# A change to a kernel

A Trainium2 kernel in Tile for eight cores. Each change is traced through the code before it is run; then its result is given, and at the end why.

## The inputs

From the reference program:

~~~python
kernel_name = 'mk_flamingo_gated_d1_seqx_r4_a6f72b'
~~~

The reference program's inputs, by name, type and shape, before any split over the cores:

~~~text
x: bfloat16 [4, 512, 512]
ctx_512: bfloat16 [4, 512, 128]
g_xattn: bfloat16 [1]
g_ffn: bfloat16 [1]
L0_xattn_W_k: bfloat16 [128, 128]
L0_xattn_b_k: bfloat16 [128]
L0_xattn_ln_gamma: bfloat16 [512]
L0_xattn_ln_beta: bfloat16 [512]
L0_ffn_gate_weight: bfloat16 [8, 512]
L0_ffn_w_gate: bfloat16 [8, 352, 512]
L0_ffn_w_up: bfloat16 [8, 352, 512]
L0_ffn_w_down: bfloat16 [8, 512, 352]
L0_ffn_sw_gate: bfloat16 [704, 512]
L0_ffn_sw_up: bfloat16 [704, 512]
L0_ffn_sw_down: bfloat16 [512, 704]
~~~

## The kernel

This version passes the check below.

~~~python
from concourse import bass, mybir
from concourse.libnrt import (
    PhysicalAddress,
    get_dma_mask_from_physical,
    logical_to_physical_core_id,
)
F32 = mybir.dt.float32
BF = mybir.dt.bfloat16
I32 = mybir.dt.int32
ALU = mybir.AluOpType
ACTF = mybir.ActivationFunctionType
AX = mybir.AxisListType
C8 = ("core_a", "core_b", "hbm")
E, CAP = 8, 128
FT = (128, 128, 96)
S512 = 512 ** -0.5
def input_shard_spec():
    return {
        "x": (("core_a", "core_b"), "hbm", None),
        "ctx_512": (("core_a", "core_b"), None, None),
        "L0_ffn_w_gate": (C8, None, None),
        "L0_ffn_w_up": (C8, None, None),
        "L0_ffn_w_down": (C8, None, None),
        "L0_ffn_sw_gate": ("hbm", ("core_a", "core_b")),
        "L0_ffn_sw_up": ("hbm", ("core_a", "core_b")),
        "L0_ffn_sw_down": (("core_a", "core_b"), "hbm"),
    }
def flat(ap):
    n = len(ap.shape) - 1
    names = " ".join("abcd"[:n])
    return ap.rearrange(f"p {names} -> p ({names})") if n > 1 else ap
def flat8(ap):
    n = len(ap.shape) - 2
    names = " ".join("abcd"[:n])
    return ap.rearrange(f"p r {names} -> p r ({names})") if n > 1 else ap
def kernel(tc, ins, outs):
    with tc.sbuf_pool(name="sb", bufs=1) as sb, tc.psum_pool(name="pm", bufs=1) as pmm, tc.manual_schedule():
        body(tc, ins, outs[0], sb, pmm)
def body(tc, ins, out, sb, pmm):
    nc = tc.nc
    V, S, G, PE, SP = nc.vector, nc.scalar, nc.gpsimd, nc.tensor, nc.sync
    def tile(shape, dt, name):
        return sb.tile(shape, dt, name=name)
    mm = [pmm.tile([128, 512], F32, name=f"mm{i}") for i in range(5)]
    tw = pmm.tile([128, 512], F32, name="tw")
    acc = [pmm.tile([128, 512], F32, name=f"acc{i}") for i in range(2)]
    turn = [0]
    def bank():
        turn[0] += 1
        return mm[turn[0] % 5]
    def bf(t):
        return t[:].bitcast(BF)
    x_sb = tile([128, 2, 512], BF, "x_sb")
    ctx_sb = tile([128, 4, 128], BF, "ctx_sb")
    w_sb = tile([128, 128], BF, "w_sb")
    gam = tile([128, 512], BF, "gam")
    bet = tile([128, 512], BF, "bet")
    gx = tile([128, 2], BF, "gx")
    gw_sb = tile([8, 512], BF, "gw_sb")
    sg_sb = tile([88, 4, 128], BF, "sg_sb")
    su_sb = tile([88, 4, 128], BF, "su_sb")
    sd_sb = tile([128, 352], BF, "sd_sb")
    wg_sb = tile([128, 3, 512], BF, "wg_sb")
    wu_sb = tile([128, 3, 512], BF, "wu_sb")
    wd_sb = tile([128, 4, 352], BF, "wd_sb")
    SP.dma_start(out=x_sb[:], in_=ins["x"][0].rearrange("(i p) h -> p i h", p=128))
    S.dma_start(out=ctx_sb[:], in_=ins["ctx_512"][0].rearrange("(p m) c -> p m c", m=4))
    SP.dma_start(out=sg_sb[:], in_=ins["L0_ffn_sw_gate"].rearrange("(p m) h -> p m h", m=4))
    SP.dma_start(out=su_sb[:], in_=ins["L0_ffn_sw_up"].rearrange("(p m) h -> p m h", m=4))
    SP.dma_start(out=sd_sb[:], in_=ins["L0_ffn_sw_down"][:, :])
    for m in range(3):
        for dst, nm in ((wg_sb, "L0_ffn_w_gate"), (wu_sb, "L0_ffn_w_up")):
            SP.dma_start(out=dst[0:FT[m], m, :], in_=ins[nm][0, 128 * m:128 * m + FT[m], :])
    SP.dma_start(out=wd_sb[:], in_=ins["L0_ffn_w_down"][0].rearrange("(c p) f -> p c f", p=128))
    ident = tile([128, 128], BF, "ident")
    onesm = tile([128, 128], BF, "onesm")
    ones1 = tile([128, 128], BF, "ones1")
    nhalf = tile([128, 1], F32, "nhalf")
    warm = tile([128, 1], F32, "warm")
    utri = tile([128, 128], BF, "utri")
    iota = tile([128, 512], F32, "iota")
    iotab = tile([128, CAP], BF, "iotab")
    iotah = tile([128, 512], mybir.dt.float16, "iotah")
    gT = tile([128, 3, E * CAP], BF, "gT")
    yT = tile([128, 4, 512 + CAP], BF, "yT")
    xs = tile([128, 4, E * CAP], BF, "xs")
    mSS = tile([128, 1088], BF, "mSS")
    mS = mSS[:, 0:704].rearrange("p (q f) -> p q f", q=2)
    mSD = mSS[:, 704:1088]
    mG = [tile([128, 4, 2, fm], BF, f"mG{m}") for m, fm in enumerate(FT)]
    mD = [tile([128, 384], BF, f"mD{h}") for h in range(4)]
    aSS = tile([128, 8, 1088], BF, "aSS")
    aGt = [tile([128, 64 * fm + 128 - fm], BF, f"aG{m}") for m, fm in enumerate(FT)]
    aG = [t[:, 0:64 * fm].rearrange("p (r f) -> p r f", r=8) for t, fm in zip(aGt, FT)]
    aD = [tile([128, 8, 3, 128], BF, f"aD{h}") for h in range(4)]
    o_sb = tile([128, 2, 2, 256], BF, "o_sb")
    o_all = tile([128, 2, 8, 2, 256], BF, "o_all")
    V.memset(ident[:], 0.0)
    V.memset(nhalf[:], -0.5)
    V.memset(onesm[:], 1.0 / 512)
    V.memset(ones1[:], 1.0)
    V.memset(acc[0][96:128, 128:192], 0.0)
    V.memset(aGt[2][:, 64 * 96:], 0.0)
    for t in mm:
        V.memset(t[:], 0.0)
    S.activation(warm[:], nhalf[:], ACTF.Exp)
    G.affine_select(out=ident[:], in_=ident[:], compare_op=ALU.not_equal, fill=1.0, base=0,
                    pattern=[[-1, 128]], channel_multiplier=1)
    G.dma_start(out=w_sb[:], in_=ins["L0_xattn_W_k"][:, :])
    G.dma_start(out=gx[:, 0:1], in_=ins["g_xattn"][:].unsqueeze(0).to_broadcast([128, 1]))
    G.dma_start(out=gx[:, 1:2], in_=ins["g_ffn"][:].unsqueeze(0).to_broadcast([128, 1]))
    G.dma_start(out=gam[:], in_=ins["L0_xattn_ln_gamma"][:].unsqueeze(0).to_broadcast([128, 512]))
    G.dma_start(out=bet[:], in_=ins["L0_xattn_ln_beta"][:].unsqueeze(0).to_broadcast([128, 512]))
    G.dma_start(out=gw_sb[:], in_=ins["L0_ffn_gate_weight"][:, :])
    G.affine_select(out=utri[:], in_=ones1[:], compare_op=ALU.is_gt, fill=0.0, base=0,
                    pattern=[[1, 128]], channel_multiplier=-1)
    G.iota(iota[:], pattern=[[1, 512]], base=0, channel_multiplier=0, allow_small_or_imprecise_dtypes=True)
    G.tensor_copy(iotab[:], iota[:, 0:CAP])
    G.tensor_copy(iotah[:], iota[:])
    nbet = tile([128, 512], BF, "nbet")
    ngam = tile([128, 512], BF, "ngam")
    G.tensor_scalar(ngam[:], gam[:], -1.0, None, ALU.mult)
    pieces = [(mSS[:], aSS[:])] + [(flat(mG[m][:]), aG[m]) for m in range(3)] + \
        [(mD[h][:], flat8(aD[h][:])) for h in range(4)]
    with tc.collective(replica_groups=[list(range(8))], shared_outs=[a for _, a in pieces] + [o_all[:]],
                       sems=len(pieces) + 2) as cc:
        def gather(n):
            m_, a_ = pieces[n]
            inc = cc.remote_dma_broadcast_einops(a_, m_, remote_sem=cc.sems[n], repeat="R p f -> S p R f")
            cc.wait_inc(cc.sems[n], inc, acquire=[a_])
        for _ in range(20):
            PE.matmul(acc[1][:, 0:128], onesm[:], ones1[:], start=True, stop=True)
        xT = tile([128, 4, 256], BF, "xT")
        p_x = bf(bank())
        xv = x_sb[:].rearrange("p i (q m) -> p i m q", m=4)
        def x_T(ms):
            for m in ms:
                for i in range(2):
                    PE.transpose(p_x[:, m * 256 + i * 128:m * 256 + i * 128 + 128], xv[:, i, m, :], ident[:])
            S.copy(xT[:, ms[0]:ms[0] + 2, :].rearrange("p a b -> p (a b)"), p_x[:, ms[0] * 256:ms[0] * 256 + 512])
        x_T((0, 1))
        p_mean = bank()
        for m in range(4):
            PE.matmul(p_mean[:, 0:128], onesm[:], ctx_sb[:, m, :], start=(m == 0), stop=(m == 3))
        for m in range(4):
            PE.matmul(p_mean[:, 128:129], ctx_sb[:, m, :], onesm[:, 0:1], start=(m == 0), stop=(m == 3))
        x_T((2, 3))
        cmean = tile([128, 129], F32, "cmean")
        V.tensor_copy(cmean[:], p_mean[:, 0:129])
        ctxc = tile([128, 4, 128], BF, "ctxc")
        V.tensor_tensor(ctxc[:], ctx_sb[:], cmean[:, 0:128].unsqueeze(1).to_broadcast([128, 4, 128]), ALU.subtract)
        p_c = bf(bank())
        for m in range(4):
            PE.transpose(p_c[:, m * 128:(m + 1) * 128], ctx_sb[:, m, :], ident[:])
        ctxcT = tile([128, 512], BF, "ctxcT")
        V.tensor_scalar(ctxcT[:].rearrange("c (p m) -> c m p", m=4), p_c[:, 0:512].rearrange("c (m p) -> c m p", m=4),
                        cmean[:, 128:129], None, ALU.subtract)
        p_a = bank()
        PE.matmul(p_a[:, 0:128], w_sb[:], w_sb[:], start=True, stop=True)
        a_sb = tile([128, 128], BF, "a_sb")
        S.copy(a_sb[:], p_a[:, 0:128])
        p = bf(tw)
        for q, t in enumerate((sg_sb, su_sb)):
            for m in range(4):
                o = q * 352 + m * 88
                PE.transpose(p[:, o:o + 88], t[:, m, :], ident[0:88, 0:88])
        S.copy(mS.rearrange("c q (p m) -> c q m p", m=4), p[:, 0:704].rearrange("c (q m p) -> c q m p", q=2, m=4))
        p_u = bank()
        for m in range(4):
            PE.matmul(p_u[:, 0:256], ctxc[:, m, :], xT[:, m, :], start=(m == 0), stop=(m == 3))
        uT = tile([128, 256], BF, "uT")
        S.copy(uT[:], p_u[:, 0:256])
        p_ac = bank()
        PE.matmul(p_ac[:], a_sb[:], ctxcT[:], start=True, stop=True)
        acT = tile([128, 512], BF, "acT")
        V.tensor_copy(acT[:], p_ac[:])
        p = bf(acc[0])
        for m, fm in enumerate(FT):
            PE.transpose(p[0:fm, m * 128:(m + 1) * 128], sd_sb[:, 128 * m:128 * m + fm], ident[:])
        S.copy(mSD, p[:, 0:384])
        gather(0)
        G.tensor_scalar(nbet[:], bet[:], -1.0, None, ALU.mult)
        def gate_up_T(m, t):
            fm = FT[m]
            p = bf(t)
            for k in range(4):
                for q, w in enumerate((wg_sb, wu_sb)):
                    o = (k * 2 + q) * fm
                    PE.transpose(p[:, o:o + fm], w[0:fm, m, k * 128:(k + 1) * 128], ident[0:fm, 0:fm])
            return flat(mG[m][:]), p[:, 0:8 * fm]
        def down_T(h, t):
            p = bf(t)
            for m, fm in enumerate(FT):
                PE.transpose(p[0:fm, m * 128:(m + 1) * 128], wd_sb[:, h, 128 * m:128 * m + fm], ident[:])
            return mD[h][:], p[:, 0:384]
        tg = tile([128, 2], F32, "tg")
        S.activation(tg[:], gx[:], ACTF.Tanh)
        tgx, tgf = tg[:, 0:1], tg[:, 1:2]
        p_s = [bank(), bank()]
        for i in range(2):
            PE.matmul(p_s[i][:], uT[:, i * 128:(i + 1) * 128], acT[:], start=True, stop=True)
        dst0, src0 = gate_up_T(0, acc[1])
        epsb, m2, nb = [], [], []
        mvs = []
        for i in range(2):
            st = tile([128, 6], F32, f"st{i}")
            mv = tile([128, 2], F32, f"mv{i}")
            V.bn_stats(st[:], x_sb[:, i, :])
            V.bn_aggr(mv[:], st[:])
            mvs.append(mv)
        for i in range(2):
            eb = tile([128, 1], F32, f"epsb{i}")
            V.tensor_scalar(eb[:], mvs[i][:, 1:2], 1e-5, 512e-6, ALU.add, ALU.mult)
            epsb.append(eb)
        r, ssq = [], []
        for i in range(2):
            q_ = tile([128, 1], F32, f"ssq{i}")
            S.activation(xs[:, i, 0:512], p_s[i][:], ACTF.Square, scale=S512, accum_out=q_[:])
            ssq.append(q_)
        S.copy(dst0, src0)
        dst1, src1 = gate_up_T(1, tw)
        dst2, src2 = gate_up_T(2, acc[0])
        for i in range(2):
            v = tile([128, 1], F32, f"v{i}")
            V.tensor_scalar(v[:], ssq[i][:], epsb[i][:], None, ALU.add)
            r_ = tile([128, 1], F32, f"r{i}")
            G.tensor_tensor(r_[:], v[:], nhalf[:], ALU.pow)
            r.append(r_)
        S.copy(dst1, src1)
        S.copy(dst2, src2)
        for n in range(1, 4):
            gather(n)
        G.memset(gT[96:128, 2, :], 0.0)
        for h in range(4):
            G.memset(yT[:, h, :], 0.0)
        dD = [down_T(h, (acc[1], tw, acc[0], acc[1])[h]) for h in range(3)]
        S.copy(*dD[0])
        S.copy(*dD[1])
        zt = [tile([128, 512], F32, f"zt{i}") for i in range(2)]
        ex = [tile([128, 512], F32, f"ex{i}") for i in range(2)]
        x2 = tile([128, 2, 512], F32, "x2")
        xhi = tile([128, 2, 512], BF, "xhi")
        xlo = tile([128, 2, 512], BF, "xlo")
        xhT = tile([128, 4, 256], BF, "xhT")
        xlT = tile([128, 4, 256], BF, "xlT")
        nmx, sm, rs, var, r2, nm = [], [], [], [], [], []
        for i in range(2):
            V.scalar_tensor_tensor(zt[i][:], p_s[i][:], r[i][:], ngam[:], ALU.mult, ALU.mult)
            mx = tile([128, 1], F32, f"mx{i}")
            V.tensor_tensor_reduce(zt[i][:], zt[i][:], nbet[:], 1.0, 3.0e38, ALU.add, ALU.min, mx[:])
            nmx.append(mx)
        for i in range(2):
            a = tile([128, 1], F32, f"m2{i}")
            V.scalar_tensor_tensor(a[:], tgx, 1.0 / 512, mvs[i][:, 0:1], ALU.mult, ALU.add)
            b = tile([128, 1], F32, f"nb{i}")
            V.tensor_scalar(b[:], a[:], -S512, None, ALU.mult)
            m2.append(a)
            nb.append(b)
        for i in range(2):
            s_ = tile([128, 1], F32, f"sm{i}")
            S.activation(ex[i][:], zt[i][:], ACTF.Exp, scale=-1.0, bias=nmx[i][:], accum_out=s_[:])
            sm.append(s_)
        dD.append(down_T(3, acc[1]))
        S.copy(*dD[2])
        S.copy(*dD[3])
        for i in range(2):
            q_ = tile([128, 1], F32, f"rs{i}")
            V.reciprocal(q_[:], sm[i][:])
            V.tensor_mul(q_[:], q_[:], tgx)
            V.scalar_tensor_tensor(x2[:, i, :], ex[i][:], q_[:], x_sb[:, i, :], ALU.mult, ALU.add)
        for i in range(2):
            q_ = tile([128, 1], F32, f"var{i}")
            S.activation(xs[:, 2 + i, 0:512], x2[:, i, :], ACTF.Square, scale=S512, bias=nb[i][:], accum_out=q_[:])
            var.append(q_)
        p_w = bank()
        def spin(n):
            for _ in range(n):
                PE.matmul(p_w[:], a_sb[:], acT[:], start=True, stop=True)
        spin(12)
        for i in range(2):
            v = tile([128, 1], F32, f"vv{i}")
            V.tensor_scalar_add(v[:], var[i][:], 1e-5)
            q_ = tile([128, 1], F32, f"r2{i}")
            G.tensor_tensor(q_[:], v[:], nhalf[:], ALU.pow)
            r2.append(q_)
        for h in range(4):
            gather(4 + h)
        S.activation(warm[:], var[1][:], ACTF.Silu)
        gs = tile([128, 6, 256], BF, "gs")
        aSv = aSS[:, :, 0:704].rearrange("p r (q f) -> p r q f", q=2)
        aSDv = aSS[:, :, 704:1088].rearrange("p (c s) (t h) -> p s t c h", s=2, t=3)
        sl = [tile([128, 512], BF, f"sl{i}") for i in range(2)]
        nsl = [0]
        def silu(pg, rows):
            nsl[0] ^= 1
            o = sl[nsl[0]][0:rows, 0:pg.shape[1]]
            S.activation(o, pg[0:rows, :], ACTF.Silu)
            return o
        def shared(ft, i):
            n = FT[ft]
            b = bank()
            for q in range(2):
                for half in range(2):
                    o = q * 256 + half * 128
                    for k in range(4):
                        PE.matmul(b[0:n, o:o + 128], aSv[:, 2 * k + half, q, ft * 128:ft * 128 + n],
                                  xhT[:, k, i * 128:(i + 1) * 128], start=(k == 0), stop=(k == 3))
            s_ = silu(b[:, 0:256], n)
            return lambda: V.tensor_tensor(gs[0:n, 2 * ft:2 * ft + 2, i * 128:(i + 1) * 128],
                                           s_.rearrange("p (a b) -> p a b", a=2),
                                           b[0:n, 256:512].rearrange("p (a b) -> p a b", a=2), ALU.mult)
        p_h = [bf(bank()), bf(bank())]
        def xhi_T(i):
            for k in range(4):
                PE.transpose(p_h[i][:, k * 128:(k + 1) * 128], xhi[:, i, k * 128:(k + 1) * 128], ident[:])
        def xh_evac(i):
            V.tensor_copy(xhT[:, :, i * 128:(i + 1) * 128], p_h[i][:, 0:512].rearrange("p (k t) -> p k t", k=4))
        for i in range(2):
            V.tensor_scalar(xhi[:, i, :], x2[:, i, :], m2[i][:], r2[i][:], ALU.subtract, ALU.mult)
            q_ = tile([128, 1], F32, f"nm{i}")
            V.scalar_tensor_tensor(q_[:], m2[i][:], -1.0, r2[i][:], ALU.mult, ALU.mult)
            nm.append(q_)
            S.activation(ex[i][:], x2[:, i, :], ACTF.Identity, scale=r2[i][:], bias=nm[i][:])
        xhi_T(0)
        spin(2)
        xh_evac(0)
        mul00 = shared(0, 0)
        xhi_T(1)
        xh_evac(1)
        V.tensor_tensor(xlo[:, 0, :], ex[0][:], xhi[:, 0, :], ALU.subtract)
        V.tensor_tensor(xlo[:, 1, :], ex[1][:], xhi[:, 1, :], ALU.subtract)
        mul00()
        mul10 = shared(1, 0)
        p_l = bf(bank())
        for i in range(2):
            for k in range(4):
                PE.transpose(p_l[:, i * 512 + k * 128:i * 512 + (k + 1) * 128], xlo[:, i, k * 128:(k + 1) * 128], ident[:])
        for i in range(2):
            S.copy(xlT[:, :, i * 128:(i + 1) * 128], p_l[:, i * 512:(i + 1) * 512].rearrange("p (k t) -> p k t", k=4))
        mul10()
        gwT = tile([128, 4, 8], BF, "gwT")
        p = bf(tw)
        for k in range(4):
            PE.transpose(p[:, 1024 - 32 + k * 8:1024 - 32 + (k + 1) * 8], gw_sb[:, k * 128:(k + 1) * 128], ident[0:8, 0:8])
        V.tensor_copy(flat(gwT[:]), p[:, 1024 - 32:1024])
        mul20 = shared(2, 0)
        mul20()
        for i in range(2):
            for n, src in enumerate((xhT, xlT)):
                for k in range(4):
                    PE.matmul(tw[:, i * 8:i * 8 + 8], src[:, k, i * 128:(i + 1) * 128], gwT[:, k, :],
                              start=(n == 0 and k == 0), stop=(n == 1 and k == 3))
        mul01 = shared(0, 1)
        iota8 = iota[:, 0:8].unsqueeze(1).to_broadcast([128, 2, 8])
        lg = tile([128, 2, 8], F32, "lg")
        V.tensor_copy(flat(lg[:]), tw[:, 0:16])
        m8 = tile([128, 2, 8], F32, "m8")
        i8 = tile([128, 2, 8], mybir.dt.uint32, "i8")
        for i in range(2):
            V.max_with_indices(out_max=m8[:, i, :], out_indices=i8[:, i, :], in_=lg[:, i, :])
        dd = tile([128, 2, 8], F32, "dd")
        V.tensor_tensor(dd[:], m8[:], m8[:, :, 0:1].to_broadcast([128, 2, 8]), ALU.subtract)
        th = tile([128, 2, 8], F32, "th")
        S.activation(flat(th[:]), flat(dd[:]), ACTF.Tanh, scale=0.5)
        i8f = tile([128, 2, 8], F32, "i8f")
        V.tensor_copy(i8f[:], i8[:])
        es = tile([128, 2, 2, 8], F32, "es")
        ls = tile([128, 2, 2, 8], F32, "ls")
        for s in range(2):
            V.tensor_tensor(es[:, s], iota8, i8f[:, :, s:s + 1].to_broadcast([128, 2, 8]), ALU.is_equal)
            V.tensor_tensor(ls[:, s], iota8, i8f[:, :, s:s + 1].to_broadcast([128, 2, 8]), ALU.is_gt)
        mx2 = tile([128, 2, 2, 8], BF, "mx2")
        V.tensor_tensor(mx2[:, :, 0, :], es[:, 0], es[:, 1], ALU.add)
        V.tensor_tensor(mx2[:, :, 1, :], ls[:, 0], ls[:, 1], ALU.add)
        mul01()
        mul11 = shared(1, 1)
        el = tile([128, 2, 8], F32, "el")
        hm = tile([128, 2, 8], F32, "hm")
        V.tensor_scalar_add(el[:], th[:], 1.0)
        V.tensor_scalar(hm[:], th[:], -1.0, 1.0, ALU.mult, ALU.add)
        V.reciprocal(hm[:], hm[:])
        V.tensor_mul(el[:], el[:], hm[:])
        z8 = tile([128, 2], F32, "z8")
        V.tensor_reduce(z8[:], el[:], AX.X, ALU.add)
        den = tile([128, 2], F32, "den")
        V.scalar_tensor_tensor(den[:], z8[:], 1e-20, el[:, :, 1], ALU.mult, ALU.add)
        V.tensor_scalar_add(den[:], den[:], 1.0)
        wv = tile([128, 2, 2], F32, "wv")
        V.reciprocal(wv[:, 0, :], den[:])
        V.tensor_mul(wv[:, 1, :], wv[:, 0, :], el[:, :, 1])
        p_pos = tw[:, 64:96]
        PE.matmul(p_pos[:, 0:8], utri[:], mx2[:, 0, 0, :], start=True, stop=True)
        PE.matmul(p_pos[:, 8:16], ones1[:], mx2[:, 0, 0, :], start=True, stop=False)
        PE.matmul(p_pos[:, 8:16], utri[:], mx2[:, 1, 0, :], start=False, stop=True)
        for i in range(2):
            PE.matmul(p_pos[:, 16:32], ones1[:], mx2[:, i].rearrange("p a b -> p (a b)"),
                      start=(i == 0), stop=(i == 1))
        mul11()
        mul21 = shared(2, 1)
        tab = tile([1, 16], I32, "tab")
        V.tensor_scalar(tab[:, 0:8], p_pos[0:1, 16:24], 1.0, float(CAP), ALU.max, ALU.min)
        V.tensor_copy(tab[:, 8:16], p_pos[0:1, 24:32])
        pos = tile([128, 32], F32, "pos")
        V.tensor_copy(pos[:], p_pos)
        pv = pos[:, 0:16].rearrange("p (i e) -> p i e", i=2)
        pm1 = tile([128, 2, 8], F32, "pm1")
        V.scalar_tensor_tensor(pm1[:], pv, 1.0, mx2[:, :, 0, :], ALU.add, ALU.mult)
        pmb = tile([128, 2, 8], BF, "pmb")
        V.tensor_scalar_add(pmb[:], pm1[:], -1.0)
        P = tile([128, 2, 8, CAP], BF, "P")
        mul21()
        for i in range(2):
            V.tensor_tensor(P[:, i], iotab[:].unsqueeze(1).to_broadcast([128, 8, CAP]),
                            pmb[:, i, :].unsqueeze(2).to_broadcast([128, 8, CAP]), ALU.is_equal)
        for i in range(2):
            for t in range(6):
                n = FT[t // 2]
                PE.matmul(acc[i][:], gs[0:n, t, i * 128:(i + 1) * 128], aSDv[0:n, t % 2, t // 2],
                          start=(t == 0), stop=False, skip_group_check=True)
        t1 = tile([128, 2, 2, 8], F32, "t1")
        t2 = tile([128, 2, 2, 8], F32, "t2")
        lp = tile([128, 2, 2], F32, "lp")
        op = tile([128, 2, 2], F32, "op")
        gp = tile([128, 2, 2], F32, "gp")
        wm = tile([128, 2, 2], F32, "wm")
        for s in range(2):
            V.tensor_tensor(t1[:, s], es[:, s], pv, ALU.mult)
        V.tensor_tensor(t2[:].rearrange("p a b e -> p (a b) e"), es[:].rearrange("p a b e -> p (a b) e"),
                        pos[:, 24:32].unsqueeze(1).to_broadcast([128, 4, 8]), ALU.mult)
        V.tensor_reduce(lp[:], t1[:], AX.X, ALU.add)
        V.tensor_reduce(op[:], t2[:], AX.X, ALU.add)
        V.scalar_tensor_tensor(wm[:], lp[:], float(CAP), wv[:], ALU.is_lt, ALU.mult)
        V.tensor_add(gp[:], lp[:], op[:])
        _, cnts = nc.values_load_multi_w_load_instructions(
            tab[0:1, 0:8], engines=[mybir.EngineType.PE], min_val=1, max_val=CAP,
            skip_runtime_bounds_check_because="the table is clamped to this range where it is written")
        srs = [PE.shape_register(e) for e in range(8)]
        for e0, e1 in ((0, 3), (3, 6), (6, 8)):
            PE.move_shape(srs[e0:e1], [[(1, cnts[e])] for e in range(e0, e1)])
        for hf in range(2):
            for k in range(4):
                p_d = bank()
                for ee in range(4):
                    e = 4 * hf + ee
                    for i in range(2):
                        PE.matmul(p_d[:, ee * CAP:(ee + 1) * CAP].shape_from_register(srs[e]),
                                  xhi[:, i, k * 128:(k + 1) * 128], P[:, i, e, :].shape_from_register(srs[e]),
                                  start=(i == 0), stop=(i == 1), skip_group_check=True)
                (V.tensor_copy, S.copy)[k % 2](xs[:, k, hf * 512:(hf + 1) * 512], p_d[:])
        def gate_up(m, hf):
            fm = FT[m]
            pg, pu = bank(), bank()
            for q, dst in enumerate((pg, pu)):
                for ee in range(4):
                    e = 4 * hf + ee
                    for k in range(4):
                        w0 = ((e * 4 + k) * 2 + q) * fm
                        PE.matmul(dst[:, ee * CAP:(ee + 1) * CAP].shape_from_register(srs[e]),
                                  aGt[m][:, w0:w0 + 128],
                                  xs[:, k, e * CAP:(e + 1) * CAP].shape_from_register(srs[e]),
                                  start=(k == 0), stop=(k == 3), skip_group_check=True)
            s_ = silu(pg, fm)
            V.tensor_tensor(gT[0:fm, m, hf * 512:(hf + 1) * 512], s_[0:fm, :], pu[0:fm, :], ALU.mult)
        Wm = tile([128, 2, 512], BF, "Wm")
        wab = [tile([128, 512], BF, f"wab{i}") for i in range(4)]
        def weigh(i):
            for s in range(2):
                V.tensor_scalar(wab[2 * i + s][:], iotah[:], gp[:, s, i:i + 1], wm[:, s, i:i + 1], ALU.is_equal, ALU.mult)
            G.tensor_add(Wm[:, i, :], wab[2 * i][:], wab[2 * i + 1][:])
        y = tile([128, 4, 512], BF, "y")
        WT = tile([128, 4, 256], BF, "WT")
        def down(h, hf):
            p_y = bank()
            for ee in range(4):
                e = 4 * hf + ee
                for m in range(3):
                    PE.matmul(p_y[:, ee * CAP:(ee + 1) * CAP].shape_from_register(srs[e]),
                              aD[h][:, e, m, :],
                              gT[:, m, e * CAP:(e + 1) * CAP].shape_from_register(srs[e]),
                              start=(m == 0), stop=(m == 2), skip_group_check=True)
            return p_y
        def pack(h, hf, p_y, ees=range(4)):
            for ee in ees:
                e = 4 * hf + ee
                (V.tensor_copy, S.copy)[h % 2](yT[:, h, bass.ds(offs[h % 2][e], CAP)],
                                               p_y[:, ee * CAP:(ee + 1) * CAP])
        def unpack(h):
            p = bf(tw)[:, (h % 2) * 512:(h % 2) * 512 + 512]
            for s in range(4):
                PE.transpose(p[:, s * 128:(s + 1) * 128], yT[:, h, s * 128:(s + 1) * 128], ident[:])
            (V.tensor_copy, S.copy)[h % 2](y[:, :, h * 128:(h + 1) * 128], p.rearrange("p (s t) -> p s t", s=4))
        def combine(c):
            for i in range(2):
                for s in range(4):
                    PE.matmul(acc[i][:, c * 256:(c + 1) * 256], WT[:, s, i * 128:(i + 1) * 128],
                              y[:, s, c * 256:(c + 1) * 256], start=False, stop=(s == 3), skip_group_check=True)
        def finish(c):
            for i in range(2):
                V.scalar_tensor_tensor(o_sb[:, c, i, :], acc[i][:, c * 256:(c + 1) * 256], tgf,
                                       x2[:, i, c * 256:(c + 1) * 256], ALU.mult, ALU.add)
        gate_up(0, 0)
        weigh(0)
        gate_up(1, 0)
        weigh(1)
        gate_up(2, 0)
        offs = []
        for eng in (mybir.EngineType.DVE, mybir.EngineType.Activation):
            _, o = nc.values_load_multi_w_load_instructions(
                tab[0:1, 8:16], engines=[eng], min_val=0, max_val=512,
                skip_runtime_bounds_check_because="prefix sums of at most 512 assignments")
            offs.append(o)
        gate_up(0, 1)
        p = bf(tw)
        for s in range(4):
            for i in range(2):
                PE.transpose(p[:, s * 256 + i * 128:s * 256 + (i + 1) * 128], Wm[:, i, s * 128:(s + 1) * 128], ident[:])
        S.copy(flat(WT[:]), p)
        gate_up(1, 1)
        p00 = down(0, 0)
        pack(0, 0, p00)
        gate_up(2, 1)
        p10 = down(1, 0)
        pack(1, 0, p10)
        p01 = down(0, 1)
        pack(0, 1, p01)
        p11 = down(1, 1)
        pack(1, 1, p11)
        p20 = down(2, 0)
        unpack(0)
        p21 = down(2, 1)
        unpack(1)
        pack(2, 0, p20, (0, 1))
        combine(0)
        finish(0)
        pack(2, 0, p20, (2, 3))
        p30 = down(3, 0)
        pack(3, 0, p30)
        pack(2, 1, p21)
        p31 = down(3, 1)
        pack(3, 1, p31)
        unpack(2)
        unpack(3)
        combine(1)
        finish(1)
        ov = out[:, :, :].rearrange("b (q i p) (c h) -> p c (b q i) h", q=2, i=2, p=128, c=2)
        for c in range(2):
            s = cc.sems[len(pieces) + c]
            for arm in tc.SwitchCoreId([mybir.EngineType.Pool, mybir.EngineType.SP]):
                me = arm.logical % 8
                here = int(arm) % 128
                phys = [logical_to_physical_core_id(arm.logical - me + k, arm.node_id_4 & 1, trn_type="TRN2")
                        for k in range(8)]
                if me:
                    to = PhysicalAddress.from_phys(phys[0], node_id=arm.node_id_4)
                    cc.remote_dma(o_all[:, c, me].rearrange("p i h -> p (i h)"),
                                  o_sb[:, c].rearrange("p i h -> p (i h)"), remote_sem=s,
                                  pid=to.pnc, routing_id=to.rid,
                                  dma_engine_mask=get_dma_mask_from_physical(here, phys[0]))
                else:
                    cc.wait_entry_barrier(synchronizes=[o_all[:, c]])
                    total = sum(bin(get_dma_mask_from_physical(phys[k], here)).count("1") for k in range(1, 8))
                    cc.wait_inc(s, total, acquire=[o_all[:, c, 1:8]])
                    SP.dma_start(out=ov[:, c, 0:2], in_=o_sb[:, c])
                    SP.dma_start(out=ov[:, c, 2:16], in_=o_all[:, c, 1:8].rearrange("p r i h -> p (r i) h"))
~~~

## The check

Each version is built for the chip and then run in the instruction-level simulator with its race detector on. The run must end, and the outputs must be finite and agree with the reference within bounds. A version can fail by a data race, a semaphore race, a deadlock, NaN or inf, wrong values, a read of memory that it has not written, or a refusal by the build. The simulator fills memory that was never written with NaN and refuses most reads of bytes that still belong to an earlier tile. Tile gives a tile its slot at its first write; tiles of one tag take their slots in the order in which the code first writes them, while other ready work may be reordered; a deadlock over slots is found when the kernel is built.

## Change 1, to the kernel above

~~~diff
--- before.py
+++ after.py
@@ -144,7 +144,12 @@
             PE.matmul(p_mean[:, 0:128], onesm[:], ctx_sb[:, m, :], start=(m == 0), stop=(m == 3))
         for m in range(4):
             PE.matmul(p_mean[:, 128:129], ctx_sb[:, m, :], onesm[:, 0:1], start=(m == 0), stop=(m == 3))
-        x_T((2, 3))
+        epsb, m2, nb, mvs, sts = [], [], [], [], []
+        for i in range(2):
+            sts.append(tile([128, 6], F32, f"st{i}"))
+            mvs.append(tile([128, 2], F32, f"mv{i}"))
+        V.bn_stats(sts[0][:], x_sb[:, 0, :])
+        V.bn_aggr(mvs[0][:], sts[0][:])
         cmean = tile([128, 129], F32, "cmean")
         V.tensor_copy(cmean[:], p_mean[:, 0:129])
         ctxc = tile([128, 4, 128], BF, "ctxc")
@@ -152,6 +157,7 @@
         p_c = bf(bank())
         for m in range(4):
             PE.transpose(p_c[:, m * 128:(m + 1) * 128], ctx_sb[:, m, :], ident[:])
+        x_T((2, 3))
         ctxcT = tile([128, 512], BF, "ctxcT")
         V.tensor_scalar(ctxcT[:].rearrange("c (p m) -> c m p", m=4), p_c[:, 0:512].rearrange("c (m p) -> c m p", m=4),
                         cmean[:, 128:129], None, ALU.subtract)
@@ -173,13 +179,18 @@
         p_ac = bank()
         PE.matmul(p_ac[:], a_sb[:], ctxcT[:], start=True, stop=True)
         acT = tile([128, 512], BF, "acT")
+        V.bn_stats(sts[1][:], x_sb[:, 1, :])
         V.tensor_copy(acT[:], p_ac[:])
+        V.bn_aggr(mvs[1][:], sts[1][:])
+        for i in range(2):
+            eb = tile([128, 1], F32, f"epsb{i}")
+            V.tensor_scalar(eb[:], mvs[i][:, 1:2], 1e-5, 512e-6, ALU.add, ALU.mult)
+            epsb.append(eb)
         p = bf(acc[0])
         for m, fm in enumerate(FT):
             PE.transpose(p[0:fm, m * 128:(m + 1) * 128], sd_sb[:, 128 * m:128 * m + fm], ident[:])
         S.copy(mSD, p[:, 0:384])
         gather(0)
-        G.tensor_scalar(nbet[:], bet[:], -1.0, None, ALU.mult)
         def gate_up_T(m, t):
             fm = FT[m]
             p = bf(t)
@@ -195,23 +206,12 @@
             return mD[h][:], p[:, 0:384]
         tg = tile([128, 2], F32, "tg")
         S.activation(tg[:], gx[:], ACTF.Tanh)
+        S.mul(nbet[:], bet[:], -1.0)
         tgx, tgf = tg[:, 0:1], tg[:, 1:2]
         p_s = [bank(), bank()]
         for i in range(2):
             PE.matmul(p_s[i][:], uT[:, i * 128:(i + 1) * 128], acT[:], start=True, stop=True)
         dst0, src0 = gate_up_T(0, acc[1])
-        epsb, m2, nb = [], [], []
-        mvs = []
-        for i in range(2):
-            st = tile([128, 6], F32, f"st{i}")
-            mv = tile([128, 2], F32, f"mv{i}")
-            V.bn_stats(st[:], x_sb[:, i, :])
-            V.bn_aggr(mv[:], st[:])
-            mvs.append(mv)
-        for i in range(2):
-            eb = tile([128, 1], F32, f"epsb{i}")
-            V.tensor_scalar(eb[:], mvs[i][:, 1:2], 1e-5, 512e-6, ALU.add, ALU.mult)
-            epsb.append(eb)
         r, ssq = [], []
         for i in range(2):
             q_ = tile([128, 1], F32, f"ssq{i}")
@@ -227,15 +227,6 @@
             G.tensor_tensor(r_[:], v[:], nhalf[:], ALU.pow)
             r.append(r_)
         S.copy(dst1, src1)
-        S.copy(dst2, src2)
-        for n in range(1, 4):
-            gather(n)
-        G.memset(gT[96:128, 2, :], 0.0)
-        for h in range(4):
-            G.memset(yT[:, h, :], 0.0)
-        dD = [down_T(h, (acc[1], tw, acc[0], acc[1])[h]) for h in range(3)]
-        S.copy(*dD[0])
-        S.copy(*dD[1])
         zt = [tile([128, 512], F32, f"zt{i}") for i in range(2)]
         ex = [tile([128, 512], F32, f"ex{i}") for i in range(2)]
         x2 = tile([128, 2, 512], F32, "x2")
@@ -249,6 +240,14 @@
             mx = tile([128, 1], F32, f"mx{i}")
             V.tensor_tensor_reduce(zt[i][:], zt[i][:], nbet[:], 1.0, 3.0e38, ALU.add, ALU.min, mx[:])
             nmx.append(mx)
+            s_ = tile([128, 1], F32, f"sm{i}")
+            S.activation(ex[i][:], zt[i][:], ACTF.Exp, scale=-1.0, bias=nmx[i][:], accum_out=s_[:])
+            sm.append(s_)
+            if i == 0:
+                S.copy(dst2, src2)
+        for n in range(1, 4):
+            gather(n)
+        dD = [down_T(h, (acc[1], tw, acc[0])[h]) for h in range(3)]
         for i in range(2):
             a = tile([128, 1], F32, f"m2{i}")
             V.scalar_tensor_tensor(a[:], tgx, 1.0 / 512, mvs[i][:, 0:1], ALU.mult, ALU.add)
@@ -257,21 +256,16 @@
             m2.append(a)
             nb.append(b)
         for i in range(2):
-            s_ = tile([128, 1], F32, f"sm{i}")
-            S.activation(ex[i][:], zt[i][:], ACTF.Exp, scale=-1.0, bias=nmx[i][:], accum_out=s_[:])
-            sm.append(s_)
-        dD.append(down_T(3, acc[1]))
-        S.copy(*dD[2])
-        S.copy(*dD[3])
-        for i in range(2):
             q_ = tile([128, 1], F32, f"rs{i}")
             V.reciprocal(q_[:], sm[i][:])
             V.tensor_mul(q_[:], q_[:], tgx)
             V.scalar_tensor_tensor(x2[:, i, :], ex[i][:], q_[:], x_sb[:, i, :], ALU.mult, ALU.add)
         for i in range(2):
+            S.copy(*dD[i])
             q_ = tile([128, 1], F32, f"var{i}")
             S.activation(xs[:, 2 + i, 0:512], x2[:, i, :], ACTF.Square, scale=S512, bias=nb[i][:], accum_out=q_[:])
             var.append(q_)
+        dD.append(down_T(3, acc[1]))
         p_w = bank()
         def spin(n):
             for _ in range(n):
@@ -283,9 +277,9 @@
             q_ = tile([128, 1], F32, f"r2{i}")
             G.tensor_tensor(q_[:], v[:], nhalf[:], ALU.pow)
             r2.append(q_)
+        G.memset(gT[96:128, 2, :], 0.0)
         for h in range(4):
-            gather(4 + h)
-        S.activation(warm[:], var[1][:], ACTF.Silu)
+            G.memset(yT[:, h, :], 0.0)
         gs = tile([128, 6, 256], BF, "gs")
         aSv = aSS[:, :, 0:704].rearrange("p r (q f) -> p r q f", q=2)
         aSDv = aSS[:, :, 704:1088].rearrange("p (c s) (t h) -> p s t c h", s=2, t=3)
@@ -315,28 +309,35 @@
                 PE.transpose(p_h[i][:, k * 128:(k + 1) * 128], xhi[:, i, k * 128:(k + 1) * 128], ident[:])
         def xh_evac(i):
             V.tensor_copy(xhT[:, :, i * 128:(i + 1) * 128], p_h[i][:, 0:512].rearrange("p (k t) -> p k t", k=4))
-        for i in range(2):
+        def norm(i):
             V.tensor_scalar(xhi[:, i, :], x2[:, i, :], m2[i][:], r2[i][:], ALU.subtract, ALU.mult)
-            q_ = tile([128, 1], F32, f"nm{i}")
-            V.scalar_tensor_tensor(q_[:], m2[i][:], -1.0, r2[i][:], ALU.mult, ALU.mult)
-            nm.append(q_)
             S.activation(ex[i][:], x2[:, i, :], ACTF.Identity, scale=r2[i][:], bias=nm[i][:])
+        for i in range(2):
+            nm.append(tile([128, 1], F32, f"nm{i}"))
+        V.scalar_tensor_tensor(nm[0][:], m2[0][:], -1.0, r2[0][:], ALU.mult, ALU.mult)
+        norm(0)
         xhi_T(0)
         spin(2)
         xh_evac(0)
+        V.scalar_tensor_tensor(nm[1][:], m2[1][:], -1.0, r2[1][:], ALU.mult, ALU.mult)
+        norm(1)
+        S.activation(warm[:], var[1][:], ACTF.Silu)
+        V.tensor_tensor(xlo[:, 0, :], ex[0][:], xhi[:, 0, :], ALU.subtract)
         mul00 = shared(0, 0)
         xhi_T(1)
         xh_evac(1)
-        V.tensor_tensor(xlo[:, 0, :], ex[0][:], xhi[:, 0, :], ALU.subtract)
         V.tensor_tensor(xlo[:, 1, :], ex[1][:], xhi[:, 1, :], ALU.subtract)
-        mul00()
         mul10 = shared(1, 0)
+        for i in (2, 3):
+            S.copy(*dD[i])
+        for h in range(2):
+            gather(4 + h)
         p_l = bf(bank())
         for i in range(2):
             for k in range(4):
                 PE.transpose(p_l[:, i * 512 + k * 128:i * 512 + (k + 1) * 128], xlo[:, i, k * 128:(k + 1) * 128], ident[:])
-        for i in range(2):
-            S.copy(xlT[:, :, i * 128:(i + 1) * 128], p_l[:, i * 512:(i + 1) * 512].rearrange("p (k t) -> p k t", k=4))
+        V.tensor_copy(xlT[:].rearrange("p k (i t) -> p i k t", i=2), p_l.rearrange("p (i k t) -> p i k t", i=2, k=4))
+        mul00()
         mul10()
         gwT = tile([128, 4, 8], BF, "gwT")
         p = bf(tw)
@@ -374,20 +375,6 @@
         V.tensor_tensor(mx2[:, :, 1, :], ls[:, 0], ls[:, 1], ALU.add)
         mul01()
         mul11 = shared(1, 1)
-        el = tile([128, 2, 8], F32, "el")
-        hm = tile([128, 2, 8], F32, "hm")
-        V.tensor_scalar_add(el[:], th[:], 1.0)
-        V.tensor_scalar(hm[:], th[:], -1.0, 1.0, ALU.mult, ALU.add)
-        V.reciprocal(hm[:], hm[:])
-        V.tensor_mul(el[:], el[:], hm[:])
-        z8 = tile([128, 2], F32, "z8")
-        V.tensor_reduce(z8[:], el[:], AX.X, ALU.add)
-        den = tile([128, 2], F32, "den")
-        V.scalar_tensor_tensor(den[:], z8[:], 1e-20, el[:, :, 1], ALU.mult, ALU.add)
-        V.tensor_scalar_add(den[:], den[:], 1.0)
-        wv = tile([128, 2, 2], F32, "wv")
-        V.reciprocal(wv[:, 0, :], den[:])
-        V.tensor_mul(wv[:, 1, :], wv[:, 0, :], el[:, :, 1])
         p_pos = tw[:, 64:96]
         PE.matmul(p_pos[:, 0:8], utri[:], mx2[:, 0, 0, :], start=True, stop=True)
         PE.matmul(p_pos[:, 8:16], ones1[:], mx2[:, 0, 0, :], start=True, stop=False)
@@ -395,7 +382,6 @@
         for i in range(2):
             PE.matmul(p_pos[:, 16:32], ones1[:], mx2[:, i].rearrange("p a b -> p (a b)"),
                       start=(i == 0), stop=(i == 1))
-        mul11()
         mul21 = shared(2, 1)
         tab = tile([1, 16], I32, "tab")
         V.tensor_scalar(tab[:, 0:8], p_pos[0:1, 16:24], 1.0, float(CAP), ALU.max, ALU.min)
@@ -408,29 +394,46 @@
         pmb = tile([128, 2, 8], BF, "pmb")
         V.tensor_scalar_add(pmb[:], pm1[:], -1.0)
         P = tile([128, 2, 8, CAP], BF, "P")
+        for i, eng in ((0, V), (1, G)):
+            eng.tensor_tensor(P[:, i], iotab[:].unsqueeze(1).to_broadcast([128, 8, CAP]),
+                              pmb[:, i, :].unsqueeze(2).to_broadcast([128, 8, CAP]), ALU.is_equal)
+        for h in range(2, 4):
+            gather(4 + h)
+        mul11()
         mul21()
-        for i in range(2):
-            V.tensor_tensor(P[:, i], iotab[:].unsqueeze(1).to_broadcast([128, 8, CAP]),
-                            pmb[:, i, :].unsqueeze(2).to_broadcast([128, 8, CAP]), ALU.is_equal)
         for i in range(2):
             for t in range(6):
                 n = FT[t // 2]
                 PE.matmul(acc[i][:], gs[0:n, t, i * 128:(i + 1) * 128], aSDv[0:n, t % 2, t // 2],
                           start=(t == 0), stop=False, skip_group_check=True)
+        el = tile([128, 2, 8], F32, "el")
+        hm = tile([128, 2, 8], F32, "hm")
+        z8 = tile([128, 2], F32, "z8")
+        den = tile([128, 2], F32, "den")
+        wv = tile([128, 2, 2], F32, "wv")
         t1 = tile([128, 2, 2, 8], F32, "t1")
         t2 = tile([128, 2, 2, 8], F32, "t2")
         lp = tile([128, 2, 2], F32, "lp")
         op = tile([128, 2, 2], F32, "op")
         gp = tile([128, 2, 2], F32, "gp")
         wm = tile([128, 2, 2], F32, "wm")
-        for s in range(2):
-            V.tensor_tensor(t1[:, s], es[:, s], pv, ALU.mult)
+        V.tensor_scalar(hm[:], th[:], -1.0, 1.0, ALU.mult, ALU.add)
+        V.tensor_scalar_add(el[:], th[:], 1.0)
+        V.tensor_tensor(t1[:, 0], es[:, 0], pv, ALU.mult)
+        V.reciprocal(hm[:], hm[:])
+        V.tensor_tensor(t1[:, 1], es[:, 1], pv, ALU.mult)
         V.tensor_tensor(t2[:].rearrange("p a b e -> p (a b) e"), es[:].rearrange("p a b e -> p (a b) e"),
                         pos[:, 24:32].unsqueeze(1).to_broadcast([128, 4, 8]), ALU.mult)
+        V.tensor_mul(el[:], el[:], hm[:])
         V.tensor_reduce(lp[:], t1[:], AX.X, ALU.add)
+        V.tensor_reduce(z8[:], el[:], AX.X, ALU.add)
         V.tensor_reduce(op[:], t2[:], AX.X, ALU.add)
+        V.scalar_tensor_tensor(den[:], z8[:], 1e-20, el[:, :, 1], ALU.mult, ALU.add)
+        V.tensor_add(gp[:], lp[:], op[:])
+        V.tensor_scalar_add(den[:], den[:], 1.0)
+        V.reciprocal(wv[:, 0, :], den[:])
+        V.tensor_mul(wv[:, 1, :], wv[:, 0, :], el[:, :, 1])
         V.scalar_tensor_tensor(wm[:], lp[:], float(CAP), wv[:], ALU.is_lt, ALU.mult)
-        V.tensor_add(gp[:], lp[:], op[:])
         _, cnts = nc.values_load_multi_w_load_instructions(
             tab[0:1, 0:8], engines=[mybir.EngineType.PE], min_val=1, max_val=CAP,
             skip_runtime_bounds_check_because="the table is clamped to this range where it is written")
@@ -510,15 +513,16 @@
                 skip_runtime_bounds_check_because="prefix sums of at most 512 assignments")
             offs.append(o)
         gate_up(0, 1)
+        p00 = down(0, 0)
+        pack(0, 0, p00)
+        gate_up(1, 1)
         p = bf(tw)
         for s in range(4):
             for i in range(2):
                 PE.transpose(p[:, s * 256 + i * 128:s * 256 + (i + 1) * 128], Wm[:, i, s * 128:(s + 1) * 128], ident[:])
-        S.copy(flat(WT[:]), p)
-        gate_up(1, 1)
-        p00 = down(0, 0)
-        pack(0, 0, p00)
+        S.copy(WT[:, 0:2, :].rearrange("p a b -> p (a b)"), p[:, 0:512])
         gate_up(2, 1)
+        S.copy(WT[:, 2:4, :].rearrange("p a b -> p (a b)"), p[:, 512:1024])
         p10 = down(1, 0)
         pack(1, 0, p10)
         p01 = down(0, 1)
@@ -527,16 +531,15 @@
         pack(1, 1, p11)
         p20 = down(2, 0)
         unpack(0)
+        unpack(1)
+        pack(2, 0, p20)
         p21 = down(2, 1)
-        unpack(1)
-        pack(2, 0, p20, (0, 1))
+        p30 = down(3, 0)
+        pack(3, 0, p30)
         combine(0)
         finish(0)
-        pack(2, 0, p20, (2, 3))
-        p30 = down(3, 0)
-        pack(3, 0, p30)
+        p31 = down(3, 1)
         pack(2, 1, p21)
-        p31 = down(3, 1)
         pack(3, 1, p31)
         unpack(2)
         unpack(3)
~~~

### Trace

1. The hunks in order.
   - Statistics: `sts`, `mvs`, `epsb` move up; `x_T((2, 3))` goes below the `p_c` transposes.
   - `acT` area: `bn_stats(sts[1])`, `bn_aggr` and `epsb`; `nbet` goes from G to `S.mul`.
   - Old statistics block deleted.
   - `S.copy(dst2, src2)`, gathers 1 to 3, `dD` and the Exp pass are reordered around `zt`; the `gT`/`yT` memsets move later.
   - `dD[0]`, `dD[1]` copied in the `var` loop; `down_T(3, acc[1])` after it.
   - `norm(i)` splits the normalisation; `warm` Silu, `xlo`, `mul00` and gathers 4 to 7 move; `xlT` is one V copy.
   - `el`..`wv` moved down; `mul11` deferred; `P[:, 1]` built on G.
   - Tail: `down(0, 0)` before `gate_up(1, 1)`; `WT` copied in halves; packs and combine reordered.

2. Names first. `epsb, m2, nb, mvs, sts = [], [], [], [], []` stands before all appends and indexings; the old definitions are gone, so nothing resets them. Tile names `st0`, `mv0`, `epsb0`, `nm0`, `sm0` are each created once. `nmx, sm, rs, var, r2, nm` is retained before the `zt` loop, which now appends `sm`. Each `eb` is computed after its `bn_aggr`: i=0 early, i=1 just before the loop. This closes.

3. Does moving `x_T((2, 3))` lose `p_x`? Counting `bank()` calls: p_x 1, p_mean 2, p_c 3, p_a 4, p_u 5 (bank 0), p_ac 6 (bank 1). p_x also sits in bank 1. The second `x_T` is still before `p_u`, which reads `xT[:, 2:4]`, and its `S.copy` is traced before `p_ac` writes bank 1. Tile orders the write behind that read. No call changed its place up to p_ac.

4. `S.mul(nbet[:], bet[:], -1.0)`: SBUF bf16 in and out, legal on ScalarE, and negation is exact. `bet` comes from a G DMA traced earlier. The first reader is `tensor_tensor_reduce(... nbet[:] ...)`, later in the trace. Both producer and reader are tracked tiles.

5. Scratch banks acc[0], acc[1], tw. `src0` is in acc[1], `src1` in tw, `src2` in acc[0].
   - `S.copy(dst0, src0)` and `S.copy(dst1, src1)` precede the `zt` loop; `S.copy(dst2, src2)` is in its i=0 trip. Gathers 1 to 3 and `dD = [down_T(...)]` follow, so all three banks are read before being overwritten, and mG is filled before each send.
   - `dD[0]` lives in acc[1]; `dD.append(down_T(3, acc[1]))` now comes after `S.copy(*dD[i])` for i=0, 1. `dD[2]` in acc[0] and `dD[3]` in acc[1] wait for the copies after `shared(1, 0)`. Who touches acc meanwhile? The spins use p_w, and the acc accumulation starts after `mul21()`. The gwT transposes use tw after `dD[1]` was copied.
   - Rows 96:128 of the third piece are read by `p[:, 0:384]` but not written by `down_T`. The earlier gate_up transposes wrote 128 rows of acc[1] (1024 columns), tw (1024) and acc[0] (768), so the rows hold finite weights there, as written memory. They meet zeroed `gT` rows.

6. Memsets of `gT[96:128, 2, :]` and `yT`: both now follow the `r2` pow on G. First reads are in `down` and `unpack`, first other writes in `gate_up` and `pack`, all later. Closed.

7. Gathers: order 0..7 is retained, one semaphore each. gather(4), (5) follow copies of mD[0], mD[1]; gather(6), (7) follow mD[2], mD[3]. `aD[0]` is first read in `down(0, 0)`, after all four. Could cores block each other? All run one order, and no send for n depends on a later gather, so no cycle forms. The body of `wait_inc` is not printed.

8. The `zt` loop: trip 0 writes zt[0], nmx[0], then Exp reads them and writes ex[0], sm[0]; trip 1 the same with index 1. `x2` comes after both. `nb` depends on `tgx` and `mvs`, both earlier, and precedes the Square. `norm(0)` needs nm[0], m2[0], r2[0], all made; norm(1) gets nm[1] in the line before it. `xlo[:, 0, :]` follows norm(0); `xlo[:, 1, :]` follows norm(1).

9. Two `sl` buffers, and the multiplies are now deferred: does a Silu overwrite a pending operand? nsl flips: shared(0,0) sl[1], shared(1,0) sl[0], then `mul00()`, `mul10()`, then shared(2,0) sl[1] with mul20 at once. shared(0,1) sl[0], `mul01()`, shared(1,1) sl[1], shared(2,1) sl[0], then `mul11()`, `mul21()`. At most two are pending, in different buffers. The third silu, in gate_up(0,0), comes after both.
   Banks: p_s 7, 8 (2, 3), p_w 9 (4), p_h 10, 11 (0, 1), shared 12 (2), 13 (3), p_l 14 (4), shared(2,0) 15 (0), 16 (1), 17 (2), 18 (3). mul00 reads bank 2 before call 17; mul11 reads bank 2 and mul21 bank 3 before p_d calls 22 and 23. Nothing is lost.

10. `xlT` copy: destination `p i k t` has steps 128, 256, 1 with counts 2, 4, 128; source `(i k t)` has steps 512, 128, 1. The transposes wrote p_l at i*512 + k*128, so the two agree. Three free dims fit the shape already used for `mS`. The Trainium skill lets VectorE read PSUM in any dtype; the output is SBUF.

11. `P[:, 1]` on G: iotab, pmb and P are all SBUF bf16, so the PSUM ban does not apply. Integers up to 127 are exact in bf16, and pmb is -1 for unselected experts. Is `is_equal` legal on G's tensor_tensor? The Trainium skill names elementwise tensor_tensor there without listing comparisons; an `ALU.pow` runs there already. No refusal follows from the lines. The pmb producer on V and the PE reader are tracked dependencies; each Q7 core reads its own partitions.

12. The router block: hm = 1-th, el = 1+th, reciprocal hm, el*hm, z8, den, +1, wv[0], wv[1], then wm. lp and op precede gp. The interleaved t1, t2 touch other tiles. `weigh` reads gp, wm later. th, es, pos remain unmodified.

13. Tail. down(0,0) needs gT columns 0:512: gate_up(0..2, 0) ran. offs exist before the first pack. Each pack writes CAP columns from its offset, so rising e must hold: h=0, 1, 2, 3 each pack half 0 before half 1. For h=2, full `pack(2, 0, p20)` precedes `pack(2, 1, p21)`. Banks: gate_up(0,1) 33, 34; p00 35; 36 to 39; p10 40, p01 41, p11 42, p20 43 (bank 3), p21 44 (4), p30 45 (0), p31 46 (1). p21 stays live across p30 and p31 in other banks. Stale columns beyond each count are finite and are overwritten or land past column 512.

14. `WT`: the tw transposes are all issued, the halves 0:512 and 512:1024 go to WT[:, 0:2] and WT[:, 2:4] (256 columns per s). Nested functions keep their own `p`, so the outer name still means tw. `unpack(0)` rewrites tw afterwards. combine(0) needs y columns 0:256 from unpack(0), (1), and WT; all precede. acc is untouched between the shared accumulation and combine.

15. Weighing: no lost producer, no clobbered buffer. The riskiest new access is the deferred `mul11` over sl[1] and bank 2, closed by `mul11()` and `mul21()` standing before the first `gate_up` and the p_d loop. The residual doubt is the G comparison. The forecast is that the version passes.

Verdict before the run: it passes the check (chance of passing: 89 in 100).

### Result

The version was refused by the build.

~~~text
AssertionError: tensor_tensor on nc.gpsimd: is_equal with in0 dt.bfloat16, in1 dt.bfloat16 and out dt.bfloat16 has no Pool-engine datapath: with a floating-point out the Pool engine runs only pow, or add, subtract and mult on floating-point inputs (neuron-cc: NCC_IBIR766 "the Pool engine only supports pow/add/subtract/mult for float TensorTensor", or NCC_IXCG966 / NCC_IXCG083 when in0 is a 32- or 64-bit integer); use nc.vector.tensor_tensor
~~~

## Trying a fix

The message refuses a `tensor_tensor` on `nc.gpsimd` with `is_equal`, bf16 inputs and a bf16 output: with a floating-point output, Pool runs only pow, add, subtract and mult. The change wrote `for i, eng in ((0, V), (1, G))` around `eng.tensor_tensor(P[:, i], ... ALU.is_equal)`, so its second trip sends `P[:, 1]` to G. `iotab`, `pmb` and `P` are all BF, as the message names. Step 11 raised the question but let it pass on the `ALU.pow` precedent, which is one of the permitted operations. The repair here supplies an engine with this comparison. V already built both halves before the change and builds `P[:, 0]` in it, so only the engine choice goes back, while the earlier place stays. G's other `tensor_tensor` calls are pow, and `weigh` uses `G.tensor_add`; both are permitted.

~~~diff
--- before.py
+++ after.py
@@ -395,7 +395,7 @@
         V.tensor_scalar_add(pmb[:], pm1[:], -1.0)
         P = tile([128, 2, 8, CAP], BF, "P")
-        for i, eng in ((0, V), (1, G)):
-            eng.tensor_tensor(P[:, i], iotab[:].unsqueeze(1).to_broadcast([128, 8, CAP]),
-                              pmb[:, i, :].unsqueeze(2).to_broadcast([128, 8, CAP]), ALU.is_equal)
+        for i in range(2):
+            V.tensor_tensor(P[:, i], iotab[:].unsqueeze(1).to_broadcast([128, 8, CAP]),
+                            pmb[:, i, :].unsqueeze(2).to_broadcast([128, 8, CAP]), ALU.is_equal)
         for h in range(2, 4):
             gather(4 + h)
~~~

Both halves of `P` now use the V comparison that the passing kernel used, with the same operands and shapes, so the refusal goes. No tile or bank is added. `mul11()` and `mul21()` still follow on V, before call 22 and call 23 of `bank()` reuse banks 2 and 3. The remaining risk is a second fault later in the reordered code, since the build stopped here; the recounted banks and scratch reads show none. Chance of passing: 90 in 100.

The patched version passed the check.

The run confirms that with both `P` halves built on V the build accepts the kernel, and that the rest of the change passes the check; the patched version was not run on a chip. The patch cures the fault and adds no ordering beyond V's own queue. It gives up the split of the `P` comparisons between V and G, while their earlier place and the rest of the change stay.

## Why change 1 failed

The deciding rule is stated in the build's message, which cites neuron-cc errors for it: on Pool the ALU operation of a two-tensor instruction is judged together with its dtypes, and a comparison with a floating-point output is not accepted. Before the change both trips ran on `V.tensor_tensor`, the engine the message recommends; that choice of engine kept the old lines legal.

On a chip. The build refuses this version, so no program exists and nothing reaches a chip.

The trace in hindsight. Step 11 reached the deciding line and asked the right question, "Is `is_equal` legal on G's tensor_tensor?". It then closed it with "an `ALU.pow` runs there already. No refusal follows from the lines." The unchecked assumption was that one accepted ALU operation on Pool vouches for another.

The printed kernel gave a warning. Its only float two-tensor forms on G are `G.tensor_tensor(r_[:], v[:], nhalf[:], ALU.pow)`, its counterpart for `r2`, and `G.tensor_add`; every two-tensor comparison, `P`, `es` and `ls` included, is on V. That pattern does not prove the rule; the exact list comes from the message. Step 15 named this comparison as residual doubt but ranked the deferred `mul11` as the riskiest access, and the patched version passed with `mul11` still deferred.

To carry over. When a change moves a `tensor_tensor` from the Vector engine to GpSimd, check the ALU operation together with the dtypes: with a floating-point output only pow, or add, subtract and mult on floating-point inputs, are accepted. Another operation already running there is no evidence for a comparison.
